# A change to a kernel

A Trainium2 kernel in raw Bass. Each change is traced through the code before it is run; then its result is given, and at the end why.

## The inputs

The reference program's inputs, by name, type and shape:

~~~text
L0_attn_x: float32 [8, 512, 128]
L0_attn_W_qkv: float32 [128, 384]
L0_attn_b_qkv: float32 [384]
L0_attn_W_out: float32 [128, 128]
L0_attn_b_out: float32 [128]
L0_ffn_gate_w: float32 [64, 128]
L0_ffn_gate_b: float32 [64]
L0_ffn_w1: float32 [64, 88, 128]
L0_ffn_w2: float32 [64, 128, 88]
L0_ffn_w3: float32 [64, 88, 128]
L0_ffn_ws1: float32 [176, 128]
L0_ffn_ws2: float32 [128, 176]
L0_ffn_ws3: float32 [176, 128]
~~~

## The kernel

This version passes the check below. Parts that the changes do not touch are left out, as marked.

~~~python
from contextlib import ExitStack
import concourse.bass as bass
from concourse import mybir
ALU = mybir.AluOpType
ACT = mybir.ActivationFunctionType
AX = mybir.AxisListType.X
F32 = mybir.dt.float32
BF16 = mybir.dt.bfloat16
I32 = mybir.dt.int32
P = 128
TOPK = 6
CAP = 64
LN_EPS = 1e-5
FEAT_EPS = 1e-4
DEN_EPS = 1e-6
HEADS = 16
CHUNK = 32
NONE = -32768.0
def macaron_kernel(nc, x, w_qkv, b_qkv, w_out, b_out, gate_wT, gate_b, w1T, w2T, w3T, ws1T, ws2T, ws3T, out):
    B, L, D = x.shape
    T = B * L
    NI = T // P
    NE = gate_wT.shape[1]
    I = w1T.shape[2]
    NS = NE * CAP // P
    E = D // HEADS
    VW = HEADS * (E + 1)
    HV = VW // 2
    NQ = L // P
    NC = P // CHUNK
    RW = 2 * NI + 1
    PER = 7
    NB = -(-NS // PER)
    LEAD = (16, 6)
    NQT = 4
    NG = 4
    GI = NI // NG
    NSH = NI // 4
    EARLY = 4
    BASE_AFTER = EARLY - 2
    QS = float(E) ** -0.5
    NH = 2 * NQ
    STATES = (0, 2, 1)
    AFTER = ((), (0, 1, 2), (3, 4), (5, 6, 7))
    ctx = ExitStack()
    with ctx:
        def sb(name, shape, dt=F32):
            return ctx.enter_context(nc.sbuf_tensor(name, shape, dt))
        def sem(name):
            return ctx.enter_context(nc.semaphore(name))
        rows_d = nc.dram_tensor("rows_d", (T, D), F32, kind="Internal").ap()
        planes_d = [nc.dram_tensor(f"planes{f}_d", (4 * T, D), F32, kind="Internal").ap() for f in range(2)]
        attn_d = nc.dram_tensor("attn_d", (T, D), F32, kind="Internal").ap()
        X = sb("X", [P, NI, D])
        A = sb("A", [P, NI, D])
        XT = sb("XT", [P, T])
        Bb = sb("Bb", [P, NE * RW])
        Cb = sb("Cb", [P, 2 * NI * (NE + 2)])
        Eb = sb("Eb", [P, NE * NI])
        w1s = sb("w1s", [P, NE, I])
# ... lines 61 to 64 left out
        before = sb("before", [P, P])
        causal = sb("causal", [P, CHUNK])
        own = sb("own", [P, VW])
        chm = sb("chm", [P, NC])
        upto = sb("upto", [P, NC])
        hm = sb("hm", [P, 4])
# ... lines 71 to 93 left out
        PL = sb("PL", [P, NI * D])
# ... lines 95 to 99 left out
        R = Bb[:, :].rearrange("p (e r) -> p e r", e=NE)
        Y = Bb[:, 0:NS * D].rearrange("p (s d) -> p s d", s=NS)
        BI = Cb[:, 0:NI * (NE + 2)].rearrange("p (i e) -> p i e", i=NI)
        RP = Cb[:, NI * (NE + 2):2 * NI * (NE + 2)].rearrange("p (i e) -> p i e", i=NI)
        OH = Cb[:, 0:NE * CAP].rearrange("p (e c) -> p e c", e=NE)
        HE = NE // NQT
        GL = [[A_flat[:, 2048 + 512 * (2 * j + k):2560 + 512 * (2 * j + k)].bitcast(BF16)
               .rearrange("p (c e) -> p c e", c=CAP) for k in range(2)] for j in range(2)]
        EX = Eb[:, :].rearrange("p (i e) -> p i e", i=NI)
        M = Eb[:, :].rearrange("p (e i) -> p e i", e=NE)
        CUM = A_flat[:, 0:NE * NI].rearrange("p (e i) -> p e i", e=NE)
        LE = Eb[:, 0:NS * NI].rearrange("p (s i) -> p s i", s=NS)
        XBT = [ring[:, k * P:(k + 1) * P] for k in range(2)]
        o = 2 * P
        SG = [ring[:, o + k * I:o + (k + 1) * I] for k in range(2)]
        o += 2 * I
        GA = [ring[:, o + k * I:o + (k + 1) * I] for k in range(2)]
        o += 2 * I
        GT = [ring[0:I, o + k * P:o + (k + 1) * P] for k in range(2)]
        SHARED_BUFS = []
        for buf in (PL, w3s[:, :, :].rearrange("p e i -> p (e i)")):
            parts = [buf[0:I, 512 * k:512 * k + 512] for k in range(8)]
            SHARED_BUFS.append((parts[0:2], parts[2:4], (parts[4:6], parts[6:8])))
        PR = A_flat[:, 0:4 * L]
        Q4 = A_flat[:, 4 * L:8 * L].rearrange("p (j t) -> p j t", j=4)
        VX = Bb[:, 0:NQ * NC * VW].rearrange("p (q h c f) -> p q h c f", q=NQ, h=HEADS, c=NC)
        o = NQ * NC * VW
        HTB, KT, QT0 = (Bb[:, o + k * L:o + (k + 1) * L] for k in range(3))
        SW = Cb[:, 0:NQ * NC * VW].rearrange("p (q c v) -> p q c v", q=NQ, c=NC)
        VN0 = Cb[:, o:o + NQ * VW]
        o += NQ * VW
        EQ, RQ, AT, OO = (Eb[:, k * L:(k + 1) * L] for k in range(4))
        spare = w3s[:, :, :].rearrange("p e i -> p (e i)")
        QT1, EK, RK = (spare[:, k * L:(k + 1) * L] for k in range(3))
        QT = (QT0, QT1)
        VN = [v.rearrange("p (q h f) -> p q h f", q=NQ, h=HEADS) for v in (VN0, spare[:, 3 * L:3 * L + NQ * VW])]
        KN = spare[:, 4 * L + NQ * VW:4 * L + NQ * VW + NC * L].rearrange("p (c q k) -> p c q k", c=NC, q=NQ)
        AN = ring[:, 0:L].rearrange("p (c k) -> p c k", c=NC)
        bank = [ctx.enter_context(nc.psum_tensor(f"bank{k}", [P, 512], F32)) for k in range(8)]
# ... lines 139 to 187 left out
        PRIMED = 1
# ... lines 189 to 200 left out
        vx_ready = sem("vx_ready")
        kn_ps = sem("kn_ps")
        kn_sb = sem("kn_sb")
        sc_ps = sem("sc_ps")
        sc_sb = sem("sc_sb")
        kv_ps = sem("kv_ps")
        kv_sb = sem("kv_sb")
        sb_ready = sem("sb_ready")
        o_ps = sem("o_ps")
        o_step = sem("o_step")
        an_ready = sem("an_ready")
        anT_ps = sem("anT_ps")
        anT_sb = sem("anT_sb")
        pr_ps = sem("pr_ps")
        oo_ready = sem("oo_ready")
        attn_out = sem("attn_out")
        oo_stored = sem("oo_stored")
        attn_in = [sem(f"attn_in{g}") for g in range(NG)]
        x_blk = x.rearrange("b l d -> (b l) d").rearrange("(p i) d -> p i d", p=P)
        out_blk = out.rearrange("b l d -> (b l) d").rearrange("(p i) d -> p i d", p=P)
        rows_blk = rows_d.rearrange("(p i) d -> p i d", p=P)
        PLANES = (A_flat, PL[:, :], Cb[:, 0:T], Bb[:, 0:T])
        N_SMALL = 12
        SHARED = ((0, 1), (4, 5))
        block = ctx.enter_context(nc.Block())
        @block.sync
        def _(sp):
            for g in range(NG):
                sp.dma_start(X[:, GI * g:GI * g + GI, :], x_blk[:, GI * g:GI * g + GI, :]).then_inc(part_in[g], 16)
            sp.dma_start(gate_s[:, :], gate_wT).then_inc(small_in, 16)
            sp.dma_start(gateb[:, :], gate_b.rearrange("(a e) -> a e", a=1).broadcast_to([P, NE])).then_inc(small_in, 16)
            sp.dma_start(ws1s[:, :], ws1T).then_inc(small_in, 16)
            sp.dma_start(ws3s[:, :], ws3T).then_inc(small_in, 16)
# ... lines 234 to 238 left out
            sp.dma_start(bq[:, 2:3], b_qkv[0:D].rearrange("(p a) -> p a", a=1)).then_inc(small_in, 16)
            sp.dma_start(bv[:, :], b_qkv[2 * D:3 * D].rearrange("(a e) -> a e", a=1).broadcast_to([P, D])).then_inc(small_in, 16)
            sp.dma_start(bo[:, :], b_out.rearrange("(a e) -> a e", a=1).broadcast_to([P, D])).then_inc(small_in, 16)
            def clear_planes(f):
                for k in range(4):
                    dst = planes_d[f][k * T:(k + 1) * T, :].rearrange("(p a i) d -> p a (i d)", p=P, i=4)
                    sp.dma_start(dst, zeros[:, :].unsqueeze(1).broadcast_to([P, NI // 4, 4 * D])).then_inc(planes_zero, 16)
            for dst, src in ((w1s, w1T), (w3s, w3T), (w2s, w2T)):
                sp.dma_start(dst[:, :, :], src).then_inc(w_in, 16)
            for f in range(2):
# ... lines 249 to 262 left out
                if f == 0:
                    clear_planes(1)
                    sp.sem_inc(oo_stored, PRIMED)
                    for b in range(B):
                        sp.wait_ge(oo_ready, PRIMED + b + 1)
                        for q in range(NQ):
                            sp.dma_start(attn_d[b * L + q * P:b * L + (q + 1) * P, :].rearrange("(c t) d -> t c d", t=CHUNK),
                                         OO[32 * q:32 * q + 32, :].rearrange("p (c d) -> p c d", c=NC)).then_inc(attn_out, 16)
                        sp.wait_ge(attn_out, 16 * NQ * (b + 1))
                        sp.sem_inc(oo_stored, 1)
                        rows = slice(P // B * b, P // B * (b + 1))
# ... lines 274 to 285 left out
        def _(pool):
            made = [0]
            def then(ins):
                made[0] += 1
                ins.then_inc(const_step, 1)
                pool.wait_ge(const_step, made[0])
            def keep(t, op, base, pattern, per_partition, fill):
                then(pool.affine_select(out=t, in_=t, compare_op=op, fill=fill, base=base, pattern=pattern,
                                        channel_multiplier=per_partition))
            def count(t, base, pattern, per_partition):
                then(pool.iota(t, pattern=pattern, base=base, channel_multiplier=per_partition,
                               allow_small_or_imprecise_dtypes=True))
# ... lines 298 to 327 left out
            for f in range(2):
                pool.wait_ge(small_in, 16 * N_SMALL)
                for g in range(NG):
                    pool.wait_ge(recip_ready, NG * f + g + 1)
                    tiles = slice(GI * g, GI * g + GI)
                    pool.tensor_tensor(out=R[:, :, NI:2 * NI].rearrange("p e i -> p i e")[:, tiles, :], in0=EX[:, tiles, :],
                                       in1=st[:, 7, tiles].unsqueeze(2).broadcast_to([P, GI, NE]),
                                       op=ALU.mult).then_inc(scores_ready, 1)
                    pool.wait_ge(scores_ready, NG * f + g + 1)
                    pool.tensor_tensor(out=BI[:, tiles, 0:NE], in0=R[:, :, NI:2 * NI].rearrange("p e i -> p i e")[:, tiles, :],
                                       in1=gateb[:, :].unsqueeze(1).broadcast_to([P, GI, NE]), op=ALU.add)\
                        .then_inc(biased, 1)
                def counts():
                    for h in range(NQT):
                        ex = slice(HE * h, HE * h + HE)
                        pool.wait_ge(base_ready, f + 1)
                        pool.tensor_tensor(out=R[:, ex, 0:NI], in0=CUM[:, ex, :],
                                           in1=st2[:, 4, ex].unsqueeze(2).broadcast_to([P, HE, NI]),
                                           op=ALU.add).then_inc(counts_ready, 1)
                def shared_gates(g):
                    SH, H3, HS = SHARED_BUFS[g >= EARLY]
                    for k in range(2):
                        n = (f * NSH + g) * 2 + k
                        pool.wait_ge(sh_copied, 2 * n + 2)
                        if g >= 2:
                            pool.wait_ge(z_ps, f * NSH + g - 1)
                        pool.tensor_tensor(out=HS[g % 2][k], in0=SH[k], in1=H3[k], op=ALU.mult).then_inc(sh_gated, 1)
                for g in range(EARLY):
                    shared_gates(g)
# ... lines 357 to 359 left out
                pool.wait_ge(rows_out, 16 * NG * (f + 1))
                def add(s):
                    if s == 0:
                        pool.wait_ge(planes_zero, 16 * 4 * (f + 1))
                    pool.wait_ge(y_sb, f * NS + s + 1)
                    n = f * (NS // 2) + s // 2
                    if n:
                        pool.wait_ge(added[s % 2], 16 * n)
                    pool.indirect_dma_start(out=planes_d[f], in_=Y[:, s, :], in_offset=None,
                                            out_offset=bass.IndirectOffsetOnAxis(ap=put_i[:, s:s + 1], axis=0),
                                            bounds_check=4 * T - 1, oob_is_err=False,
                                            compute_op=ALU.add).then_inc(added[s % 2], 16)
                fetched = 0
                for s in range(NS):
                    ahead = min(NS, s + 1 + max(LEAD[1], LEAD[0] - s // 2))
                    for t in range(fetched, ahead):
# ... lines 376 to 379 left out
                        pool.indirect_dma_start(out=A[:, t, :], out_offset=None, in_=rows_d,
                                                in_offset=bass.IndirectOffsetOnAxis(ap=tok_i[:, t:t + 1], axis=0),
                                                bounds_check=T - 1, oob_is_err=False).then_inc(gathered[t % 8], 16)
                    fetched = ahead
                    add(s)
                def add_planes(g):
                    cols = slice(g * GI * D, (g + 1) * GI * D)
                    pool.wait_ge(part_in[g], 16 + 64 * (f + 1))
                    pool.tensor_tensor(out=PLANES[2][:, cols], in0=PLANES[2][:, cols], in1=PLANES[3][:, cols],
                                       op=ALU.add).then_inc(planes_added, 1)
                for g in range(EARLY, NSH):
                    if g >= NSH - 2:
# ... lines 392 to 395 left out
                if f == 0:
                    pool.wait_ge(group_ready, NG)
                    pool.sem_inc(vx_ready, PRIMED)
                    def block_diagonal(b, par):
                        pool.wait_ge(v_ready, b + 1)
                        pool.wait_ge(o_ps, PRIMED + b)
                        for c in range(NC):
                            pool.tensor_tensor(out=VX[:, :, :, c, :].rearrange("p q h f -> p (q h) f"),
                                               in0=VN[par].rearrange("p q h f -> p (q h) f"),
                                               in1=chm[:, c:c + 1].unsqueeze(2).broadcast_to([P, NQ * HEADS, E + 1]),
                                               op=ALU.mult).then_inc(vx_ready, 1)
                    with pool.Fori(0, B // 2) as i:
                        block_diagonal(2 * i, 0)
                        block_diagonal(2 * i + 1, 1)
        @block.scalar
        def _(act):
            act.wait_ge(ident_ready, 1)
            def norm(n, token_order, exponentials=None):
                def copies(j):
                    for g in (2 * j, 2 * j + 1):
                        act.wait_ge(xT_ps, n * NSH + g + 1)
                        if token_order:
                            dst = XT[:, :].rearrange("d (p i) -> d i p", i=NI)[:, 4 * g:4 * g + 4, :]
                            src = bank[g % 2][:, :].rearrange("d (i p) -> d i p", i=4)
                        else:
                            dst, src = XT[:, 512 * g:512 * g + 512], bank[g % 2][:, :]
                        act.activation(dst, src, ACT.Copy).then_inc(xT_sb, 1)
                def normalise(j):
                    act.wait_ge(scale_ready, NG * n + j + 1)
                    for i in range(GI * j, GI * j + GI):
                        ins = act.activation(A[:, i, :], X[:, i, :], ACT.Identity, bias=st[:, 1, i:i + 1],
                                             scale=st[:, 4, i:i + 1])
                    ins.then_inc(normed[j], 1)
# ... lines 429 to 442 left out
            def ffn(f):
                def exponentials(g):
                    act.wait_ge(shifted, NG * f + g + 1)
                    for i in range(GI * g, GI * g + GI):
                        ins = act.activation(EX[:, i, :], bank[2 + g][:, (i % GI) * NE:(i % GI + 1) * NE], ACT.Exp,
                                             bias=st[:, 5, i:i + 1], accum_out=st[:, 6, i:i + 1])
                    ins.then_inc(exp_done, 1)
                norm(2 * f, False, exponentials)
                for g in range(2, NG):
                    exponentials(g)
                def shared_copies(g):
                    SH, H3, HS = SHARED_BUFS[g >= EARLY]
                    for k in range(2):
                        n = (f * NSH + g) * 2 + k
                        b1, b3 = SHARED[k]
                        act.wait_ge(sh_ps, n + 1)
                        if n >= 2:
                            act.wait_ge(sh_gated, n - 1)
                        act.activation(SH[k], bank[b1][0:I, :], ACT.Silu).then_inc(sh_copied, 1)
                        act.activation(H3[k], bank[b3][0:I, :], ACT.Copy).then_inc(sh_copied, 1)
                def shared_add(g):
                    act.wait_ge(z_ps, f * NSH + g + 1)
                    act.activation(X[:, 4 * g:4 * g + 4, :].rearrange("p i d -> p (i d)"), bank[7][:, :], ACT.Copy,
                                   scale=0.5).then_inc(z_added, 1)
                def shared(first, last):
                    for g in range(first, last + 1):
                        if g < last:
                            shared_copies(g)
                        if g > first:
                            shared_add(g - 1)
                shared(0, EARLY)
                def copy_xbT(s):
                    act.wait_ge(xbT_ps, f * NS + s + 1)
                    if s >= 2:
                        act.wait_ge(h_ps, f * NS + s - 1)
                    act.activation(XBT[s % 2], bank[(0, 5)[s % 2]][:, 0:P], ACT.Copy).then_inc(xbT_sb, 1)
                def silu(s):
                    act.wait_ge(h_ps, f * NS + s + 1)
                    if s >= 2:
                        act.wait_ge(gated, f * NS + s - 1)
                    act.activation(SG[s % 2], bank[2 + s % 2][:, 0:I], ACT.Silu)\
                        .then_inc(silu_done, 1)
                def copy_gT(s):
                    act.wait_ge(gT_ps, f * NS + s + 1)
                    if s >= 2:
                        act.wait_ge(y_ps, f * NS + s - 1)
                    act.activation(GT[s % 2], bank[(1, 6)[s % 2]][0:I, 0:P], ACT.Copy).then_inc(gT_sb, 1)
                for s in range(NS + 3):
                    if s < NS:
                        copy_xbT(s)
                    if 1 <= s <= NS:
                        silu(s - 1)
                    if 2 <= s <= NS + 1:
                        copy_gT(s - 2)
                shared(EARLY, NSH)
# ... lines 498 to 504 left out
            def slice_h(b):
                act.wait_ge(v_ps, PRIMED + b)
                act.activation(HTB, XT[:, bass.ds(b * L, L)], ACT.Copy).then_inc(hTb_sb, 1)
            def features(b):
                act.wait_ge(qT_ps, b + 1)
                act.wait_ge(q_ready, PRIMED + b)
                act.activation(EQ, bank[0][:, :], ACT.Exp, bias=bq[:, 2:3], scale=QS).then_inc(q_read, 1)
                act.activation(RQ, bank[0][:, :], ACT.Relu, bias=bq[:, 2:3], scale=QS).then_inc(q_read, 1)
                act.wait_ge(kT_ps, b + 1)
                act.wait_ge(k_ready, PRIMED + b)
                act.activation(EK, bank[1][:, :], ACT.Exp, bias=bq[:, 1:2]).then_inc(k_read, 1)
                act.activation(RK, bank[1][:, :], ACT.Relu, bias=bq[:, 1:2]).then_inc(k_read, 1)
            def split_q(b, par):
                act.wait_ge(q_ready, PRIMED + b + 1)
                act.wait_ge(sc_ps, PRIMED + 4 * b)
                for j in range(4):
                    act.activation(Q4[:, j, :], QT[par], ACT.Copy, scale=hm[:, j:j + 1]).then_inc(q4_ready, 1)
            def copy_kn(b):
                act.wait_ge(kn_ps, b + 1)
                act.wait_ge(kv_ps, PRIMED + NH * b)
                for c in range(NC):
                    act.activation(KN[:, c, :, :].rearrange("p q k -> p (q k)"), bank[3][:, :], ACT.Copy,
                                   scale=upto[:, c:c + 1]).then_inc(kn_sb, 1)
            def copy_anT(b):
                act.wait_ge(anT_ps, PRIMED + b + 1)
                act.wait_ge(pr_ps, PRIMED + b)
                act.activation(AT, bank[3][:, :], ACT.Copy).then_inc(anT_sb, 1)
            def step(b, par, first=False, last=False):
                if not last:
                    features(b + 1)
                    if not (isinstance(b, int) and b + 2 >= B):
                        slice_h(b + 2)
                if not first:
                    copy_anT(b - 1)
                if not last:
                    split_q(b + 1, 1 - par)
                    copy_kn(b + 1)
# ... lines 542 to 556 left out
        def _(pe):
            pe.wait_ge(ident_ready, 1)
            def xT(n, g):
                pe.wait_ge(normed[g // 2], n + 1)
                if g >= 2:
                    pe.wait_ge(xT_sb, n * NSH + g - 1)
                for i in range(4 * g, 4 * g + 4):
                    ins = pe.transpose(bank[g % 2][:, (i % 4) * P:(i % 4 + 1) * P], A[:, i, :], ident[:, :])
                ins.then_inc(xT_ps, 1)
            def ffn(f):
                def logits(g):
                    pe.wait_ge(xT_sb, 2 * f * NSH + 2 * g + 2)
                    for i in range(8 * g, 8 * g + 8):
                        ins = pe.matmul(bank[2 + g][:, (i % 8) * NE:(i % 8 + 1) * NE], XT[:, i * P:(i + 1) * P],
                                        gate_s[:, :], start=True, stop=True)
                    ins.then_inc(logits_ps, 1)
# ... lines 573 to 581 left out
                def shared_hidden(g, k):
                    n = (f * NSH + g) * 2 + k
                    if g == 0 and k == 1:
                        pe.wait_ge(exp_done, NG * (f + 1))
                    if g == EARLY:
                        pe.wait_ge(y_sb, (f + 1) * NS)
                    if g:
                        pe.wait_ge(sh_copied, 2 * (n - 1))
                    for w, bk in zip((ws1s, ws3s), SHARED[k]):
                        ins = pe.matmul(bank[bk][0:I, :], w[:, k * I:(k + 1) * I], XT[:, 512 * g:512 * g + 512],
                                        start=True, stop=True)
                    ins.then_inc(sh_ps, 1)
                def shared_out(g):
                    n = f * NSH + g
                    if n:
                        pe.wait_ge(z_added, n)
                    pe.matmul(bank[7][:, :], twice[:, :], X[:, 4 * g:4 * g + 4, :].rearrange("p i d -> p (i d)"),
                              start=True, stop=False, skip_group_check=True)
                    pe.wait_ge(sh_gated, 2 * n + 2)
                    for i in range(4):
                        for k in range(2):
                            ins = pe.matmul(bank[7][:, i * D:(i + 1) * D], SHARED_BUFS[g >= EARLY][2][g % 2][k][:, i * P:(i + 1) * P], ws2s[:, k, :],
                                            start=False, stop=(k == 1), skip_group_check=True)
                    ins.then_inc(z_ps, 1)
                def base():
                    pe.wait_ge(totals, f + 1)
                    pe.matmul(bank[6][:, 0:NE], before[:, :], st2[:, 1, :], start=True, stop=True).then_inc(base_ps, 1)
                def look_up():
                    for s in range(NS):
# ... lines 611 to 636 left out
                def looked_up(bk):
                    pe.wait_ge(slots_ready, NB * f + bk - 1)
                def xb_turn(s):
                    if s == 1:
                        looked_up(5)
                    pe.wait_ge(gathered[s % 8], 16 * (f * (NS // 8) + s // 8 + 1))
                    if s >= 2:
                        pe.wait_ge(xbT_sb, f * NS + s - 1)
                    pe.transpose(bank[(0, 5)[s % 2]][:, 0:P], A[:, s, :], ident[:, :]).then_inc(xbT_ps, 1)
                def hidden(s):
                    pe.wait_ge(xbT_sb, f * NS + s + 1)
                    if s < 2:
                        looked_up(2 + s)
                    if s >= 2:
                        pe.wait_ge(gated, f * NS + s - 1)
                    for w, off in ((w1s, 0), (w3s, I)):
                        for k in range(2):
                            ins = pe.matmul(bank[2 + s % 2][CAP * k:CAP * k + CAP, off:off + I], XBT[s % 2][:, CAP * k:CAP * k + CAP],
                                            w[:, 2 * s + k, :], start=True, stop=True)
                    ins.then_inc(h_ps, 1)
                def g_turn(s):
                    pe.wait_ge(gated, f * NS + s + 1)
                    if s == 1:
                        looked_up(6)
                    if s >= 2:
                        pe.wait_ge(gT_sb, f * NS + s - 1)
                    pe.transpose(bank[(1, 6)[s % 2]][0:I, 0:P], GA[s % 2], ident[:, :]).then_inc(gT_ps, 1)
                def expert_out(s):
                    pe.wait_ge(gT_sb, f * NS + s + 1)
                    if s >= 2:
                        pe.wait_ge(y_sb, f * NS + s - 1)
                    for k in range(2):
                        ins = pe.matmul(bank[(4, 7)[s % 2]][CAP * k:CAP * k + CAP, 0:D], GT[s % 2][:, CAP * k:CAP * k + CAP],
                                        w2s[:, 2 * s + k, :], start=True, stop=True)
                    ins.then_inc(y_ps, 1)
# ... lines 672 to 686 left out
            ffn(0)
            for g in range(NSH):
                xT(1, g)
            pe.wait_ge(xT_sb, 2 * NSH)
            for s in (v_ps, sc_ps, kv_ps, pr_ps, o_ps, anT_ps):
                pe.sem_inc(s, PRIMED)
            def project(b):
                pe.wait_ge(hTb_sb, b + 1)
                if not (isinstance(b, int) and b == 0):
                    pe.wait_ge(kv_sb, PRIMED + NH * (b - 1))
                    pe.wait_ge(q_read, 2 * b)
                    pe.wait_ge(v_ready, b)
                    pe.wait_ge(k_read, 2 * b)
                pe.matmul(bank[0][:, :], wqkv[:, 0:D], HTB, start=True, stop=True).then_inc(qT_ps, 1)
                pe.matmul(bank[1][:, :], wqkv[:, D:2 * D], HTB, start=True, stop=True).then_inc(kT_ps, 1)
                for q in range(NQ):
                    ins = pe.matmul(bank[2][:, q * D:(q + 1) * D], HTB[:, q * P:(q + 1) * P], wqkv[:, 2 * D:3 * D],
                                    start=True, stop=True)
                ins.then_inc(v_ps, 1)
            def turn_k(b):
                if not (isinstance(b, int) and b == 0):
                    pe.wait_ge(oo_ready, PRIMED + b - 1)
                pe.wait_ge(k_ready, PRIMED + b + 1)
                for q in range(NQ):
                    ins = pe.transpose(bank[3][:, q * P:(q + 1) * P], KT[:, q * P:(q + 1) * P], ident[:, :])
                ins.then_inc(kn_ps, 1)
            def turn_out(b):
                if not (isinstance(b, int) and b == B - 1):
                    pe.wait_ge(kn_sb, PRIMED + NC * (b + 2))
                pe.wait_ge(an_ready, 2 * (b + 1))
                for c in range(NC):
                    ins = pe.transpose(bank[3][:, c * P:(c + 1) * P], AN[:, c, :], ident[:, :])
                ins.then_inc(anT_ps, 1)
            def project_out(b):
                pe.wait_ge(anT_sb, b + 1)
                for c in range(NC):
                    ins = pe.matmul(bank[3][:, c * D:(c + 1) * D], AT[:, c * P:(c + 1) * P], wout[:, :],
                                    start=True, stop=True)
                ins.then_inc(pr_ps, 1)
            def step(b, par, first=False, last=False):
                if not last:
                    project(b + 1)
                pe.wait_ge(q4_ready, 4 * b + 4)
                pe.wait_ge(k_ready, PRIMED + b + 1)
                if not first:
                    turn_out(b - 1)
                for g in range(4):
                    rows = slice(32 * g, 32 * g + 32)
                    for q in range(NQ):
                        for c in range(NC):
                            t0 = q * P + c * CHUNK
                            ins = pe.matmul(bank[4 + g][CHUNK * c:CHUNK * c + CHUNK, q * P:(q + 1) * P]
                                            .rearrange("p (j t) -> p j t", j=4),
                                            KT[rows, t0:t0 + CHUNK], Q4[rows, :, t0:t0 + CHUNK],
                                            start=True, stop=True)
                    ins.then_inc(sc_ps, 1)
                    if g == 1:
                        pe.wait_ge(kn_sb, PRIMED + NC * (b + 1))
                        if last:
                            pe.wait_ge(v_ready, b + 1)
                        else:
                            pe.wait_ge(v_ready, b + 2)
                            pe.wait_ge(q_read, 2 * (b + 2))
                            pe.wait_ge(k_read, 2 * (b + 2))
                    for m in AFTER[g]:
                        q = m // 2
                        if m >= len(STATES):
                            pe.wait_ge(kv_sb, PRIMED + NH * b + m + 1 - len(STATES))
                        for k in range(1 if m == NH - 1 else 2):
                            ins = pe.matmul(bank[STATES[m % len(STATES)]][:, k * VW:(k + 1) * VW], KN[:, 2 * (m % 2) + k, q, :],
                                            VN[par][:, q, :, :].rearrange("p h f -> p (h f)"), start=True, stop=True)
                        ins.then_inc(kv_ps, 1)
                if not first:
                    project_out(b - 1)
                pe.wait_ge(vx_ready, PRIMED + NC * (b + 1))
                pe.wait_ge(sc_sb, 4 * b + 4)
                for h in range(HEADS):
                    ob = bank[4 + h // 8][:, 0:NC * HV].rearrange("p (c h f) -> p c h f", c=NC, h=8)
                    for q in range(NQ):
                        o = (h // 4) * L + q * P + (h % 4) * CHUNK
                        pe.matmul(ob[32 * q:32 * q + 32, :, h % 8, :], PR[:, o:o + CHUNK],
                                  VX[:, q, h, :, :], start=(h % 8 == 0), stop=False, skip_group_check=True)
                pe.wait_ge(kv_sb, PRIMED + NH * (b + 1))
                pe.wait_ge(sb_ready, (NQ - 1) * (b + 1))
                for half in range(2):
                    for c in range(NC):
                        for q in range(NQ):
                            if q + c == 0:
                                continue
                            t0 = q * P + c * CHUNK
                            before_c = SW[:, q, c - 1, :] if c else SW[:, q - 1, NC - 1, :]
                            ins = pe.matmul(bank[4 + half][32 * q:32 * q + 32, c * HV:(c + 1) * HV], QT[par][:, t0:t0 + CHUNK],
                                            before_c[:, half * HV:(half + 1) * HV], start=False, stop=True, skip_group_check=True)
                ins.then_inc(o_ps, 1)
                if not last:
                    turn_k(b + 1)
            project(0)
            turn_k(0)
            step(0, 0, first=True)
            with pe.Fori(0, (B - 2) // 2) as i:
                step(2 * i + 1, 1)
                step(2 * i + 2, 0)
            step(B - 1, 1, last=True)
            turn_out(B - 1)
            project_out(B - 1)
            ffn(1)
        @block.vector
        def _(dve):
            steps = [0]
            def then(ins):
                steps[0] += 1
                ins.then_inc(dve_step, 1)
                dve.wait_ge(dve_step, steps[0])
            def over(v, n):
                return v.unsqueeze(2).broadcast_to([P, v.shape[1], n])
            dve.memset(zeros[:, :], 0.0).then_inc(zero_set, 1)
            dve.memset(top8[:, :, :], 0.0)
# ... lines 804 to 821 left out
                def stats(g):
                    for i in range(GI * g, GI * g + GI):
                        ins = dve.bn_stats(bn[:, i, :], X[:, i, :])
                    then(ins)
                    for i in range(GI * g, GI * g + GI):
                        ins = dve.bn_aggr(mv[:, i, :], bn[:, i, :])
                    ins.then_inc(stats_ready, 1)
                def scales(g):
                    dve.wait_ge(std_ready, NG * n + g + 1)
                    cols = slice(GI * g, GI * g + GI)
                    then(dve.reciprocal(st[:, 4, cols], st[:, 3, cols]))
                    dve.scalar_tensor_tensor(st[:, 1, cols], mv[:, cols, 0], -1.0, st[:, 4, cols], ALU.mult, ALU.mult)\
                        .then_inc(scale_ready, 1)
# ... lines 835 to 847 left out
            def ffn(f):
# ... lines 849 to 852 left out
                def shift(g):
                    dve.wait_ge(logits_ps, NG * f + g + 1)
                    lg = bank[2 + g][:, :].rearrange("p (i e) -> p i e", i=GI)
                    tiles = slice(GI * g, GI * g + GI)
                    then(dve.tensor_reduce(st[:, 6, tiles], lg, AX, ALU.max))
                    dve.tensor_scalar(st[:, 5, tiles], st[:, 6, tiles], -1.0, None, ALU.mult).then_inc(shifted, 1)
                def total(g):
                    dve.wait_ge(exp_done, NG * f + g + 1)
                    tiles = slice(GI * g, GI * g + GI)
                    dve.reciprocal(st[:, 7, tiles], st[:, 6, tiles]).then_inc(recip_ready, 1)
                def top(g):
                    dve.wait_ge(biased, NG * f + g + 1)
                    tiles = slice(GI * g, GI * g + GI)
                    for i in range(GI * g, GI * g + GI):
                        ins = dve.max(top8[:, i, :], BI[:, i, 0:NE])
                    then(ins)
                    dve.memset(top8[:, tiles, TOPK:TOPK + 1], -1e30)
                    then(dve.memset(top8[:, tiles, TOPK + 1:TOPK + 2], -2e30))
                    for i in range(GI * g, GI * g + GI):
                        ins = dve.match_replace(RP[:, i, :], top8[:, i, :], BI[:, i, :], -3e30)
                    return ins
# ... lines 874 to 900 left out
                def one_hot(h):
                    ex = slice(HE * h, HE * h + HE)
                    c_h = slot_ce[:, :, ex]
                    ge, lt = GL[h % 2]
                    if h >= 2:
                        dve.wait_ge(table_ready, NQT * f + h - 1)
                    dve.tensor_tensor(ge, c_h, bnd[:, 0:1, ex].broadcast_to([P, CAP, HE]), ALU.is_ge)
                    then(dve.tensor_tensor(lt, c_h, bnd[:, 1:2, ex].broadcast_to([P, CAP, HE]), ALU.is_lt))
                    dve.tensor_tensor(OH[:, ex, :].rearrange("p e c -> p c e"), ge, lt, ALU.mult).then_inc(table_ready, 1)
                def slots(b):
                    ss = slice(PER * b, min(PER * b + PER, NS))
# ... lines 912 to 919 left out
                    dve.tensor_copy(tok_i[:, ss], sl[:, 1, ss])
                    dve.tensor_tensor(put_i[:, ss], sl[:, 1, ss], plane0[:, ss], ALU.add).then_inc(tokens_ready, 1)
                    then(dve.tensor_tensor(LE[:, ss, :], LE[:, ss, :], bk[:, :, NI:2 * NI], ALU.mult))
                    dve.tensor_reduce(sl[:, 2, ss], LE[:, ss, :], AX, ALU.add).then_inc(slots_ready, 1)
                one_hot(0)
                for h in range(1, NQT):
# ... lines 926 to 930 left out
                def gate(s):
                    dve.wait_ge(silu_done, f * NS + s + 1)
                    if s >= 2:
                        dve.wait_ge(gT_ps, f * NS + s - 1)
                    dve.tensor_tensor(GA[s % 2], SG[s % 2], bank[2 + s % 2][:, I:2 * I], ALU.mult).then_inc(gated, 1)
                def weigh(s):
                    dve.wait_ge(y_ps, f * NS + s + 1)
                    dve.tensor_scalar(Y[:, s, :], bank[(4, 7)[s % 2]][:, 0:D], sl[:, 2, s:s + 1], 0.5,
                                      ALU.mult, ALU.mult).then_inc(y_sb, 1)
                for s in range(NS + 3):
                    if 1 <= s <= NS:
# ... lines 942 to 946 left out
            for v in VN:
                then(dve.memset(v, 1.0))
            for s in (q_ready, k_ready, kv_sb, oo_ready):
                dve.sem_inc(s, PRIMED)
            def feature(b, k, e, r, dst, last_readers):
                dve.wait_ge((q_read, k_read)[k], 2 * (b + 1))
                dve.tensor_scalar(e, e, 1.0, FEAT_EPS, ALU.min, ALU.add).then_inc(phi_step, 1)
                dve.wait_ge(phi_step, 2 * b + k + 1)
                dve.wait_ge(*last_readers)
                dve.tensor_tensor(dst, e, r, ALU.add).then_inc((q_ready, k_ready)[k], 1)
            def value(b, par):
                dve.wait_ge(v_ps, PRIMED + b + 1)
                if not (isinstance(b, int) and b < 2):
                    dve.wait_ge(vx_ready, PRIMED + NC * (b - 1))
                    dve.wait_ge(kv_ps, PRIMED + NH * (b - 1))
                dve.tensor_tensor(VN[par][:, :, :, 0:E],
                                  bank[2][:, :].rearrange("p (q h f) -> p q h f", q=NQ, h=HEADS),
                                  bv[:, :].rearrange("p (h f) -> p h f", h=HEADS).unsqueeze(1)
                                  .broadcast_to([P, NQ, HEADS, E]), ALU.add).then_inc(v_ready, 1)
            def q_feature(b, par):
                n = PRIMED if isinstance(b, int) and b < 2 else PRIMED + b - 1
                feature(b, 0, EQ, RQ, QT[par], (o_ps, n))
            def k_feature(b):
                feature(b, 1, EK, RK, KT, (sc_ps, PRIMED + 4 * b))
            def project_bias(b):
                dve.wait_ge(pr_ps, PRIMED + b + 1)
                dve.wait_ge(oo_stored, PRIMED + b)
                dve.tensor_tensor(OO.rearrange("p (c d) -> p c d", c=NC),
                                  bank[3][:, :].rearrange("p (c d) -> p c d", c=NC),
                                  bo[:, :].unsqueeze(1).broadcast_to([P, NC, D]), ALU.add).then_inc(oo_ready, 1)
            def step(b, par, first=False, last=False):
                if not last:
                    value(b + 1, 1 - par)
                    q_feature(b + 1, 1 - par)
                for g in range(4):
                    dve.wait_ge(sc_ps, PRIMED + 4 * b + g + 1)
                    if g == 0:
                        dve.wait_ge(o_ps, PRIMED + b)
                    dve.tensor_tensor(PR[:, g * L:(g + 1) * L].rearrange("p (n t) -> p n t", t=CHUNK),
                                      bank[4 + g][:, :].rearrange("p (n t) -> p n t", t=CHUNK),
                                      causal[:, :].unsqueeze(1).broadcast_to([P, L // CHUNK, CHUNK]),
                                      ALU.mult).then_inc(sc_sb, 1)
                    for m in AFTER[g]:
                        q = m // 2
                        n = 1 if m == NH - 1 else 2
                        dve.wait_ge(kv_ps, PRIMED + NH * b + m + 1)
                        dve.tensor_tensor(SW[:, q, 2 * (m % 2):2 * (m % 2) + n, :],
                                          bank[STATES[m % len(STATES)]][:, 0:n * VW].rearrange("p (c v) -> p c v", c=n),
                                          own[:, :].unsqueeze(1).broadcast_to([P, n, VW]), ALU.mult).then_inc(kv_sb, 1)
                        if q and m % 2:
                            n = NC if q < NQ - 1 else NC - 1
                            dve.wait_ge(kv_sb, PRIMED + NH * b + 2 * q + 2)
                            if q > 1:
                                dve.wait_ge(sb_ready, (NQ - 1) * b + q - 1)
                            dve.tensor_tensor(SW[:, q, 0:n, :], SW[:, q, 0:n, :],
                                              SW[:, q - 1, NC - 1:NC, :].broadcast_to([P, n, VW]), ALU.add).then_inc(sb_ready, 1)
                if not last:
                    k_feature(b + 1)
                if not first:
                    project_bias(b - 1)
                dve.wait_ge(o_ps, PRIMED + b + 1)
                if not first:
                    dve.wait_ge(anT_ps, PRIMED + b)
                for k in range(2):
                    ob = bank[4 + k][:, 0:NC * HV].rearrange("p (n f) -> p n f", f=E + 1)
                    den = top8[:, 8 * k:8 * k + 4, :].rearrange("p a b -> p (a b)")
                    rec = top8[:, 8 * k + 4:8 * k + 8, :].rearrange("p a b -> p (a b)")
                    dve.tensor_scalar(den, ob[:, :, E], DEN_EPS, None, ALU.add).then_inc(o_step, 1)
                    dve.wait_ge(o_step, 4 * b + 2 * k + 1)
                    dve.reciprocal(rec, den).then_inc(o_step, 1)
                    dve.wait_ge(o_step, 4 * b + 2 * k + 2)
                    dve.tensor_tensor(AN[:, :, k * 8 * E:(k + 1) * 8 * E].rearrange("p c (h f) -> p c h f", h=8),
                                      bank[4 + k][:, 0:NC * HV].rearrange("p (c h f) -> p c h f", c=NC, h=8)[:, :, :, 0:E],
                                      rec.rearrange("p (c h) -> p c h", c=NC).unsqueeze(3)
                                      .broadcast_to([P, NC, 8, E]), ALU.mult).then_inc(an_ready, 1)
            value(0, 0)
            q_feature(0, 0)
# ... lines 1024 to 1032 left out
def kernel(**inputs):
# ... lines 1034 to 1056 left out
    for name, v in laid.items():
        v = _np.ascontiguousarray(v)
        arrays[f"in_{name}"] = v
        args.append(nc.dram_tensor(f"in_{name}", v.shape, _mybir.dt.from_np(v.dtype), kind="ExternalInput").ap())
    out = nc.dram_tensor("out_x", laid["x"].shape, _mybir.dt.from_np(laid["x"].dtype), kind="ExternalOutput").ap()
# ... lines 1062 to 1065 left out
~~~

## The check

Each version is built for the chip and then run in the instruction-level simulator with its race detector on. The run must end, and the outputs must be finite and agree with the reference within bounds. A version can fail by a data race, a semaphore race, a deadlock, NaN or inf, wrong values, a read of memory that it has not written, or a refusal by the build. The simulator fills memory that was never written with NaN and refuses most reads of bytes that still belong to an earlier tile.

## Change 1, to the kernel above

~~~diff
--- before.py
+++ after.py
@@ -26,6 +26,7 @@
     E = D // HEADS
     VW = HEADS * (E + 1)
     HV = VW // 2
+    GW = 4 * (E + 1)
     NQ = L // P
     NC = P // CHUNK
     RW = 2 * NI + 1
@@ -39,9 +40,8 @@
     EARLY = 4
     BASE_AFTER = EARLY - 2
     QS = float(E) ** -0.5
-    NH = 2 * NQ
     STATES = (0, 2, 1)
-    AFTER = ((), (0, 1, 2), (3, 4), (5, 6, 7))
+    AFTER = ((), (0, 1), (2,), (3,))
     ctx = ExitStack()
     with ctx:
         def sb(name, shape, dt=F32):
@@ -125,7 +125,7 @@
         VX = Bb[:, 0:NQ * NC * VW].rearrange("p (q h c f) -> p q h c f", q=NQ, h=HEADS, c=NC)
         o = NQ * NC * VW
         HTB, KT, QT0 = (Bb[:, o + k * L:o + (k + 1) * L] for k in range(3))
-        SW = Cb[:, 0:NQ * NC * VW].rearrange("p (q c v) -> p q c v", q=NQ, c=NC)
+        SW = Cb[:, 0:NQ * NC * GW].rearrange("p (q c v) -> p q c v", q=NQ, c=NC)
         VN0 = Cb[:, o:o + NQ * VW]
         o += NQ * VW
         EQ, RQ, AT, OO = (Eb[:, k * L:(k + 1) * L] for k in range(4))
@@ -207,6 +207,7 @@
         kv_sb = sem("kv_sb")
         sb_ready = sem("sb_ready")
         o_ps = sem("o_ps")
+        even_ps = sem("even_ps")
         o_step = sem("o_step")
         an_ready = sem("an_ready")
         anT_ps = sem("anT_ps")
@@ -521,7 +522,7 @@
                     act.activation(Q4[:, j, :], QT[par], ACT.Copy, scale=hm[:, j:j + 1]).then_inc(q4_ready, 1)
             def copy_kn(b):
                 act.wait_ge(kn_ps, b + 1)
-                act.wait_ge(kv_ps, PRIMED + NH * b)
+                act.wait_ge(kv_ps, PRIMED + NQ * b)
                 for c in range(NC):
                     act.activation(KN[:, c, :, :].rearrange("p q k -> p (q k)"), bank[3][:, :], ACT.Copy,
                                    scale=upto[:, c:c + 1]).then_inc(kn_sb, 1)
@@ -693,7 +694,7 @@
             def project(b):
                 pe.wait_ge(hTb_sb, b + 1)
                 if not (isinstance(b, int) and b == 0):
-                    pe.wait_ge(kv_sb, PRIMED + NH * (b - 1))
+                    pe.wait_ge(kv_sb, PRIMED + NQ * (b - 1))
                     pe.wait_ge(q_read, 2 * b)
                     pe.wait_ge(v_ready, b)
                     pe.wait_ge(k_read, 2 * b)
@@ -748,13 +749,15 @@
                             pe.wait_ge(v_ready, b + 2)
                             pe.wait_ge(q_read, 2 * (b + 2))
                             pe.wait_ge(k_read, 2 * (b + 2))
-                    for m in AFTER[g]:
-                        q = m // 2
-                        if m >= len(STATES):
-                            pe.wait_ge(kv_sb, PRIMED + NH * b + m + 1 - len(STATES))
-                        for k in range(1 if m == NH - 1 else 2):
-                            ins = pe.matmul(bank[STATES[m % len(STATES)]][:, k * VW:(k + 1) * VW], KN[:, 2 * (m % 2) + k, q, :],
-                                            VN[par][:, q, :, :].rearrange("p h f -> p (h f)"), start=True, stop=True)
+                    for q in AFTER[g]:
+                        if q >= len(STATES):
+                            pe.wait_ge(kv_sb, PRIMED + NQ * b + q + 1 - len(STATES))
+                        for c in range(NC if q < NQ - 1 else NC - 1):
+                            for j in range(4):
+                                ins = pe.matmul(bank[STATES[q % len(STATES)]][32 * j:32 * j + 32, c * GW:(c + 1) * GW],
+                                                KN[:, c, q, 32 * j:32 * j + 32],
+                                                VN[par][:, q, 4 * j:4 * j + 4, :].rearrange("p h f -> p (h f)"),
+                                                start=True, stop=True)
                         ins.then_inc(kv_ps, 1)
                 if not first:
                     project_out(b - 1)
@@ -766,27 +769,31 @@
                         o = (h // 4) * L + q * P + (h % 4) * CHUNK
                         pe.matmul(ob[32 * q:32 * q + 32, :, h % 8, :], PR[:, o:o + CHUNK],
                                   VX[:, q, h, :, :], start=(h % 8 == 0), stop=False, skip_group_check=True)
-                pe.wait_ge(kv_sb, PRIMED + NH * (b + 1))
+                pe.wait_ge(kv_sb, PRIMED + NQ * (b + 1))
                 pe.wait_ge(sb_ready, (NQ - 1) * (b + 1))
-                for half in range(2):
+                for g in (0, 2, 1, 3):
+                    rows = slice(32 * g, 32 * g + 32)
+                    if g == 1:
+                        pe.wait_ge(even_ps, b + 1)
                     for c in range(NC):
                         for q in range(NQ):
                             if q + c == 0:
                                 continue
                             t0 = q * P + c * CHUNK
-                            before_c = SW[:, q, c - 1, :] if c else SW[:, q - 1, NC - 1, :]
-                            ins = pe.matmul(bank[4 + half][32 * q:32 * q + 32, c * HV:(c + 1) * HV], QT[par][:, t0:t0 + CHUNK],
-                                            before_c[:, half * HV:(half + 1) * HV], start=False, stop=True, skip_group_check=True)
+                            before_c = SW[rows, q, c - 1, :] if c else SW[rows, q - 1, NC - 1, :]
+                            o = c * HV + (g % 2) * GW
+                            ins = pe.matmul(bank[4 + g // 2][32 * q:32 * q + 32, o:o + GW], QT[par][rows, t0:t0 + CHUNK],
+                                            before_c, start=False, stop=True, skip_group_check=True)
+                    if g == 2:
+                        ins.then_inc(even_ps, 1)
                 ins.then_inc(o_ps, 1)
                 if not last:
                     turn_k(b + 1)
             project(0)
             turn_k(0)
             step(0, 0, first=True)
-            with pe.Fori(0, (B - 2) // 2) as i:
-                step(2 * i + 1, 1)
-                step(2 * i + 2, 0)
-            step(B - 1, 1, last=True)
+            for b in range(1, B):
+                step(b, b % 2, last=b == B - 1)
             turn_out(B - 1)
             project_out(B - 1)
             ffn(1)
@@ -958,7 +965,7 @@
                 dve.wait_ge(v_ps, PRIMED + b + 1)
                 if not (isinstance(b, int) and b < 2):
                     dve.wait_ge(vx_ready, PRIMED + NC * (b - 1))
-                    dve.wait_ge(kv_ps, PRIMED + NH * (b - 1))
+                    dve.wait_ge(kv_ps, PRIMED + NQ * (b - 1))
                 dve.tensor_tensor(VN[par][:, :, :, 0:E],
                                   bank[2][:, :].rearrange("p (q h f) -> p q h f", q=NQ, h=HEADS),
                                   bv[:, :].rearrange("p (h f) -> p h f", h=HEADS).unsqueeze(1)
@@ -986,20 +993,19 @@
                                       bank[4 + g][:, :].rearrange("p (n t) -> p n t", t=CHUNK),
                                       causal[:, :].unsqueeze(1).broadcast_to([P, L // CHUNK, CHUNK]),
                                       ALU.mult).then_inc(sc_sb, 1)
-                    for m in AFTER[g]:
-                        q = m // 2
-                        n = 1 if m == NH - 1 else 2
-                        dve.wait_ge(kv_ps, PRIMED + NH * b + m + 1)
-                        dve.tensor_tensor(SW[:, q, 2 * (m % 2):2 * (m % 2) + n, :],
-                                          bank[STATES[m % len(STATES)]][:, 0:n * VW].rearrange("p (c v) -> p c v", c=n),
-                                          own[:, :].unsqueeze(1).broadcast_to([P, n, VW]), ALU.mult).then_inc(kv_sb, 1)
-                        if q and m % 2:
-                            n = NC if q < NQ - 1 else NC - 1
-                            dve.wait_ge(kv_sb, PRIMED + NH * b + 2 * q + 2)
+                    for q in AFTER[g]:
+                        n = NC if q < NQ - 1 else NC - 1
+                        dve.wait_ge(kv_ps, PRIMED + NQ * b + q + 1)
+                        dve.tensor_tensor(SW[:, q, 0:n, :].rearrange("p c (j f) -> p c j f", j=4),
+                                          bank[STATES[q % len(STATES)]][:, 0:n * GW].rearrange("p (c j f) -> p c j f", c=n, j=4),
+                                          hm[:, :].unsqueeze(1).unsqueeze(3).broadcast_to([P, n, 4, E + 1]),
+                                          ALU.mult).then_inc(kv_sb, 1)
+                        if q:
+                            dve.wait_ge(kv_sb, PRIMED + NQ * b + q + 1)
                             if q > 1:
                                 dve.wait_ge(sb_ready, (NQ - 1) * b + q - 1)
                             dve.tensor_tensor(SW[:, q, 0:n, :], SW[:, q, 0:n, :],
-                                              SW[:, q - 1, NC - 1:NC, :].broadcast_to([P, n, VW]), ALU.add).then_inc(sb_ready, 1)
+                                              SW[:, q - 1, NC - 1:NC, :].broadcast_to([P, n, GW]), ALU.add).then_inc(sb_ready, 1)
                 if not last:
                     k_feature(b + 1)
                 if not first:
~~~

### Trace

1. Hunks in order.
 - Constants: `GW = 4 * (E + 1)` added, `NH` removed, `AFTER` now lists blocks q: `((), (0, 1), (2,), (3,))`.
 - `SW` view of `Cb`: last dimension VW becomes GW.
 - New semaphore `even_ps`.
 - ACT `copy_kn`, PE `project`, DVE `value`: NH becomes NQ in waits on `kv_ps` and `kv_sb`.
 - PE state matmuls: per q, c and j, a 32-partition output in banks 0, 2, 1, 0.
 - PE inter-chunk matmuls: K=32 row groups in order 0, 2, 1, 3, banks 4 and 5, with an `even_ps` wait.
 - PE: `Fori` becomes a Python loop.
 - DVE: state evacuation masked by `hm` instead of `own`, and the running add at width GW.

2. Sizes. `OO[32 * q:32 * q + 32]` with NQ blocks over 128 partitions fits NQ=4, and `bank[0][:, :]` taking L columns fits L=512. D=128, so E=8, VW=144, HV=72, GW=36, NC=4. `SW` takes 4·4·36=576 columns of `Cb`. `VN0` still starts at o=2304, because `o = NQ * NC * VW` is unchanged. The view only shrinks, so no new overlap arises.

3. Does the state layout mean the same thing? The matmul takes `KN[:, c, q, 32 * j:32 * j + 32]` as stationary, so features 32j..32j+31 land on partitions 32j.., and `VN[par][:, q, 4 * j:4 * j + 4, :]` gives 36 columns for heads 4j..4j+3. Feature p belongs to head p//8, so within its group the right column block is (p%32)//8. The mask must be one there. The lines that fill `hm` are left out. Its printed use, `Q4[:, j, :]` scaled by `hm[:, j:j + 1]` and paired with `KT[rows, ...]` to give head 4g+j, requires exactly that pattern. The values agree.

4. State operand legality. The largest c is 3, so columns reach 144, inside one bank. Output starts are 0, 32, 64, 96, and K=128 for all, so these are column tiles of one row tile; the Trainium skill lets different column tiles use one bank on disjoint partitions. Each has `start=True`, which clears bits over the bank in quadrant j, while nothing is accumulated later, so cleared bits cost no data. For q=3 only c=0..2 are written, and DVE reads `0:n * GW` with n=3, which is 108 columns. Every byte read was written by all four j.

5. Bank reuse and counts. Step b gives four `kv_ps` increments and four `kv_sb` increments. q=0, 1, 2 use banks 0, 2, 1, behind `v_ready`, `q_read` and `k_read` for project(b+1). q=3 returns to bank 0 and waits `kv_sb >= 1 + 4b + 1`, the evacuation of q=0. project(b+1) waits `kv_sb >= 1 + 4b`: all states of steps 0..b-1 evacuated. First trip, project(1): threshold 1, the primed value, and no states exist yet. Middle, b=3: 13, which is 1+12. In the last step, b=7, no projection happens; bank 0 holds the q=3 state of step 6, and step 6 itself waited `kv_sb >= 1 + 28` before its inter-chunk matmuls. No stale bank is overwritten early.

6. Buffers behind the changed waits. `copy_kn(b)` waits `kv_ps >= 1 + 4b`, so steps 0..b-1 have finished reading `KN`. `value(b)` waits `1 + 4(b-1)`, so step b-2, the last user of that `VN` parity, is done. Both match the old meaning at half the count per step.

7. DVE evacuation. `hm` becomes [P, n, 4, 9] with strides 0, 1, 0; the output and the PSUM input carry the same three free dimensions. The existing `AN` write likewise uses three free dimensions with a zero-stride last one. One input is in PSUM and one in SBUF, which the Trainium skill allows on VectorE. The output is fp32 in SBUF.

8. The running add. For q=1 the wait is `kv_sb >= 1 + 4b + 2`, covering the SW writes of q=0 and q=1. For q=2 it is 1+4b+3, plus `sb_ready >= 3b + 1`, the q=1 add. For q=3 it is 1+4b+4, plus 3b+2. Three increments per step match PE's `(NQ - 1) * (b + 1)`. `SW[:, 3, 3, :]` is never written; the reads use c-1 ≤ 2 at q=3, and q-1 ≤ 2 with chunk 3 at c=0. Closed by those indices.

9. SW reuse between steps. DVE overwrites SW at step b in g=1. It passed `dve.wait_ge(o_ps, PRIMED + b)` at the end of step b-1, and `o_ps` rides on the last g=3 matmul. The Trainium skill says matmuls complete in program order, so all four row groups have finished reading.

10. Inter-chunk columns. For g=1 the bank is 4 and o = c·72+36, heads 4..7. For g=2 the bank is 5 and o = c·72. These match `ob` arranged (c h f) with h=8. Operands `QT[par][rows, ...]` and `SW[rows, ...]` share start partition 32g; 96 is already used by `KT[rows, ...]`. The intra-chunk matmuls start a bank and quadrant only at h%8==0, and the eight heads set all 288 columns, so `start=False` adds.

11. Do row tiles collide in one bank? The Trainium skill warns that different row tiles may not write one bank and quadrant at once. g=0 writes bank 4 from row 0, then g=2 writes bank 5 from row 64: different banks. g=1 would hit bank 4 from row 32, but first `pe.wait_ge(even_ps, b + 1)` holds; `even_ps` is attached to the last g=2 matmul, and in-order completion makes g=0 finished too. g=1 and g=3 again use separate banks. Trips b=0, 3, 7 wait for 1, 4, 8, one increment per step.

12. The neighbour before g=0 is the K=128 `PR` group writing banks 4 and 5. It occupies every row group, including those of g=0 and g=2, so it is not a disjoint row tile running beside them; the skill's measured collision is between row tiles of one tiling mode and says nothing of this mixture. Bank 4 was last written by h=7, 32 matmuls earlier, and bank 5 is revisited after 15 g=0 matmuls. Some residual doubt stays. After g=3, `turn_k` writes bank 3, and the next scores in bank 4 follow `an_ready` in `turn_out`.

13. Unrolled loop. range(1, B) with `b % 2` gives parity 1, 0, ..., 1, as the old Fori did for even B, with `last` only at B-1. With integers, `turn_out(b - 1)` never sees B-1 inside a step, so its `kn_sb` wait stays. `project` and `turn_k` skip their waits only at b=0.

14. Deadlock? DVE g=1 waits on q=0 and q=1, which PE issues after score group 1; PE's q=3 needs only q=0, evacuated in DVE's g=1. The `even_ps` wait follows its own increment. No cycle. Whether left-out lines still name `NH` cannot be seen; every printed use was replaced.

15. Weighing: no fault found. The riskiest access is the g=1 matmul into bank 4 from another row group than g=0, closed by `pe.wait_ge(even_ps, b + 1)`. The forecast is a pass, with small doubt over the mixed row sizes in step 12.

Verdict before the run: it passes the check (chance of passing: 86 in 100).

### Result

The version passed the check. It also gave the right result on a Trainium2 chip.

## Why change 1 passed

A near version failed with a data race:

~~~text
PsumBankConflict: PSUM bank conflict (core 0): PE WRITE(bank4) and the earlier PE WRITE(bank4) both use PSUM bank 4, partitions 32-63, and nothing orders them: the earlier instruction is PE instruction #738 and engine PE is only synchronized with PE instructions through #661. PSUM collision: two Tensor Engine matmuls from different row tiles (stationary operands at SBUF partitions 0 and 32, tiling mode 32x32) write the same PSUM bank quadrant (partitions 32-63 and 32-63) without ordering. The PE array runs different row tiles of one tiling mode concurrently; on trn2 this is NRT error 1004 (PSUM_COLLISION) at 4 or more fp32 columns per matmul and silently wrong sums at 1-2 columns.
[cut]
~~~

From that version to this one:

~~~diff
--- before.py
+++ after.py
@@ -208,4 +208,5 @@
         sb_ready = sem("sb_ready")
         o_ps = sem("o_ps")
+        even_ps = sem("even_ps")
         o_step = sem("o_step")
         an_ready = sem("an_ready")
@@ -771,6 +772,8 @@
                 pe.wait_ge(kv_sb, PRIMED + NQ * (b + 1))
                 pe.wait_ge(sb_ready, (NQ - 1) * (b + 1))
-                for g in range(4):
+                for g in (0, 2, 1, 3):
                     rows = slice(32 * g, 32 * g + 32)
+                    if g == 1:
+                        pe.wait_ge(even_ps, b + 1)
                     for c in range(NC):
                         for q in range(NQ):
@@ -782,4 +785,6 @@
                             ins = pe.matmul(bank[4 + g // 2][32 * q:32 * q + 32, o:o + GW], QT[par][rows, t0:t0 + CHUNK],
                                             before_c, start=False, stop=True, skip_group_check=True)
+                    if g == 2:
+                        ins.then_inc(even_ps, 1)
                 ins.then_inc(o_ps, 1)
                 if not last:
@@ -788,8 +793,6 @@
             turn_k(0)
             step(0, 0, first=True)
-            with pe.Fori(0, (B - 2) // 2) as i:
-                step(2 * i + 1, 1)
-                step(2 * i + 2, 0)
-            step(B - 1, 1, last=True)
+            for b in range(1, B):
+                step(b, b % 2, last=b == B - 1)
             turn_out(B - 1)
             project_out(B - 1)
~~~

The weakest place is the inter-chunk loop. The replaced code used `QT[par][:, t0:t0 + CHUNK]`, all 128 partitions, so it had no row tiles. The change slices 32 rows, and `bank[4 + g // 2]` sends g=0 and g=1 to bank 4, g=2 and g=3 to bank 5.

The deciding rule is in the Trainium skill's PSUM page and in the message: different row tiles of one tiling mode must not write one bank quadrant at once, and software must order them.

The near version ran `range(4)` without `even_ps`. Its message names bank 4, partitions 32-63, stationary partitions 0 and 32, mode 32x32. That fits g=0 against g=1 at q=1; the chunk is not named. PE instruction #738 was the earlier write and PE was synchronized only through #661.

Here the order is `(0, 2, 1, 3)`. The last g=2 matmul increments `even_ps`, and `pe.wait_ge(even_ps, b + 1)` stands before g=1. Matmuls complete in program order, so that count also covers g=0. Afterwards g=1 alone uses bank 4 and g=3 alone bank 5. The reorder lets g=0 and g=2 share one wait, being in different banks. The wait without the reorder was not run.

The trace in hindsight. The forecast was right. Step 11 decided it: the two banks, the wait before g=1 and the thresholds 1, 4 and 8 for b=0, 3 and 7 are right. The counts in steps 5 and 8 also recount correctly: `kv_sb` rises by 4 per step and `sb_ready` by 3.

Step 3 inferred the pattern of `hm` from its use with `Q4`, since its fill is left out; the right result supports that. Step 12's doubt about K=128 matmuls followed by K=32 ones raised no report in the simulator, and the chip run gave the right result; no rule for that mixture is shown by it. Step 14 could not see left-out uses of `NH`; the build went through.

To carry over. When a full-height matmul is split into 32-row groups, list the PSUM bank and quadrant each row group writes, and require a semaphore wait or an explicit drain between two different row groups that share one.
